# Batched causal attention, gated feed-forward layers and a decaying linear recurrence

A Trainium2 kernel in raw Bass, and a series of changes to it. Each change is traced through the code, then its result is given.

The kernel loads the weights once, then runs the loop `nc.Fori(0, NB)` over eight sequences of 1024 tokens; the code covers attention, feed-forward layers and a recurrence built up in `LEVELS` doubling steps. Each engine has its own program inside a block, and semaphores alone order one engine against another. Matmul results, other than those that `pv` puts in `PB[6]` and `PB[7]`, pass through a ring of six PSUM banks in the order of `PLAN`: the tensor engine counts finished groups in `filled`, and the scalar and vector engines count drained banks in `act_emptied` and `dve_emptied`. For attention, `q` and `k` are split into three bf16 parts in `spl`, which DMAs issued by the sync engine stack into `qst` and `kst`; `pt` later reuses the bytes of `spl`. In the recurrence the vector engine rescales `qd` and the Pool engine rescales `kk` in place at every level, between the tensor engine's `level` groups.

## The inputs

The reference program's inputs, by name, type and shape:

~~~text
L0_attn_a_x: float32 [8, 1024, 256]
L0_attn_a_Wq: float32 [256, 256]
L0_attn_a_Wk: float32 [256, 256]
L0_attn_a_Wv: float32 [256, 256]
L0_attn_a_Wo: float32 [256, 256]
L0_attn_b_maa_x: float32 [256]
L0_attn_b_maa_w: float32 [256]
L0_attn_b_maa_k: float32 [256]
L0_attn_b_maa_v: float32 [256]
L0_attn_b_maa_r: float32 [256]
L0_attn_b_maa_g: float32 [256]
L0_attn_b_maa_w1: float32 [256, 160]
L0_attn_b_maa_w2: float32 [5, 32, 256]
L0_attn_b_Wr: float32 [256, 256]
L0_attn_b_Wk: float32 [256, 256]
L0_attn_b_Wv: float32 [256, 256]
L0_attn_b_Wo: float32 [256, 256]
L0_attn_b_gate_w1: float32 [256, 64]
L0_attn_b_gate_w2: float32 [64, 256]
L0_attn_b_time_decay: float32 [256]
L0_attn_b_decay_w1: float32 [256, 64]
L0_attn_b_decay_w2: float32 [64, 256]
L0_attn_b_u: float32 [4, 64]
L0_attn_b_ln_g: float32 [256]
L0_attn_b_ln_b: float32 [256]
L0_ffn_w_gate: int32 [768, 256]
L0_ffn_w_up: int32 [768, 256]
L0_ffn_w_down: int32 [256, 768]
~~~

## The kernel

This version passes the check below. Parts that the changes do not touch are left out, as marked.

~~~python
import concourse.bass as bass
from concourse import mybir
from contextlib import ExitStack
NB, T, D = 8, 1024, 256
NT = T // 128
HALF = 512
NC = D // 128
NH, DH = 16, 16
HG = 4
NG = NH // HG
HID = 768
NM = HID // 128
DMIX, NMIX = 32, 5
DLOW = 64
WH = 64
NEG = -1.0e38
RING = 6
SPLIT_Q = [0, 0, 1, 1, 0, 2]
SPLIT_K = [0, 1, 0, 1, 2, 0]
AUG = DH * 6
MIX_ORDER = [0, 4, 3, 1, 2]
LEVELS = 7
def score_units():
    return [(j, f) for j in range(NT) for f in (0, 1) if 128 * j < HALF * (f + 1)]
def max_pieces():
    out = []
    for i in range(NT):
        out.append((i, 0, min(HALF, 128 * (i + 1)), i))
        if i >= 4:
            out.append((i, HALF, 128 * (i + 1) - HALF, NT + i - 4))
    return out
UNITS = score_units()
PIECES = max_pieces()
NPC = len(PIECES) * HG
LAG = 6
def psum_plan():
    p = []
    def add(kind, n, who):
        p.extend((kind, i, who) for i in range(n))
    def ffn(k):
        add(f"ln{k}", 4, "act")
        for f in (0, 1):
            for e in range(2 * NM):
                p.append((f"gu{k}", 2 * NM * f + e, "dve"))
                if f == 1 and e in (3, 7):
                    p.append((f"dn{k}", e // 4, "dve"))
        p.extend((f"dn{k}", i, "dve") for i in (2, 3))
# ... lines 48 to 68 left out
    for n in range(NMIX):
        p.extend(("mix", 4 * n + i, "dve") for i in range(4))
        for m in mixed[n]:
            add(*m)
    add("diag", 8, "dve")
    add("level", LEVELS * 4, "dve")
    add("kt", 4, "act")
    add("kv", 4, "dve")
# ... lines 77 to 81 left out
PLAN = psum_plan()
NTH = {(kind, i): n for n, (kind, i, _) in enumerate(PLAN)}
_seen = {"act": 0, "dve": 0}
RANK = []
for _, _, _who in PLAN:
    _seen[_who] += 1
    RANK.append(_seen[_who])
def build(nc, x_in, w_at, cs, b_vec, b_mat, ffn_w, consts, out, stop_after=None):
    f32, bf16, i32 = mybir.dt.float32, mybir.dt.bfloat16, mybir.dt.int32
    ALU, ACT, AX = mybir.AluOpType, mybir.ActivationFunctionType, mybir.AxisListType
    S8 = 1.0 / 127.0
    ctx = ExitStack()
    with ctx:
        def sb(name, shape, dt=f32):
            return ctx.enter_context(nc.sbuf_tensor(name, shape, dt))
        sems = []
        def sem(name):
            s = ctx.enter_context(nc.semaphore(name))
            sems.append(s)
            return s
# ... lines 102 to 135 left out
        ARENA = 27 * 1024
        arena = sb("arena", [128, ARENA])
        at = [0]
        def take(n, dt=f32, first=None):
            if first is not None:
                at[0] = first
            a = arena[:, at[0]:at[0] + n]
            at[0] += n
            assert at[0] <= ARENA, at[0]
            return a if dt == f32 else a.bitcast(dt)
        qst = take(8192, bf16, 0).rearrange("p (h t) -> p h t", h=NH)
        kst = take(8192, bf16).rearrange("p (h t) -> p h t", h=NH)
        ptf = take(6144)
        pt = ptf.rearrange("p (u h t) -> p u h t", u=3, h=HG)
        spl = ptf.bitcast(bf16).rearrange("p (m q s t) -> p m q s t", m=2, q=2, s=3)
        vp = take(4096).rearrange("p (i h d) -> p i h d", i=NT, h=NH)
        rden = take(1024).rearrange("p (f t) -> p f t", f=2)
# ... lines 153 to 156 left out
        def ct(a):
            return a.rearrange("p (c t) -> p c t", c=NC)
        xx_f = take(2048, f32, 0)
        xx, zT = ct(xx_f), ct(xx_f)
        xxx_f = take(2048)
        xxx, kn = ct(xxx_f), xxx_f.rearrange("p (c n i) -> p c n i", c=NC, n=NT)
        lora_f = take(2048)
        lora, S = ct(lora_f), lora_f[:, 0:1024].rearrange("p (c n j) -> p c n j", c=NC, n=NT)
        xf_f = take(4096)
        xf = xf_f.rearrange("p (b c t) -> p b c t", b=2, c=NC)
        A = xf_f.rearrange("p (c n h t) -> p c n h t", c=NC, n=NT, h=2)
        th = take(1024)
        wdec = ct(take(2048))
        kk = ct(take(2048))
        ku = ct(take(2048))
        tot = ct(take(2048))
        vt = take(2048).rearrange("p (i n) -> p i n", i=NT)
        gt = take(2048).rearrange("p (i n) -> p i n", i=NT)
        qd = take(4096).rearrange("p (c h t) -> p c h t", c=NC, h=2)
        PB = [ctx.enter_context(nc.psum_tensor(f"PB{i}", [128, 512], f32)) for i in range(8)]
        s_w = sem("weights_loaded")
        s_cast = sem("weights_cast")
        s_zero = sem("consts_zeroed")
        filled = sem("psum_filled")
        act_emptied = sem("act_emptied")
        dve_emptied = sem("dve_emptied")
        x_loaded = [sem(f"x_loaded{i}") for i in (0, 1)]
        arena_set = sem("arena_set")
        ln_stat = [sem(f"ln_stat{k}") for k in range(4)]
        ln_aggr = [sem(f"ln_aggr{k}") for k in range(4)]
        ln_eps = [sem(f"ln_eps{k}") for k in range(4)]
        ln_rstd = [sem(f"ln_rstd{k}") for k in range(4)]
        ln_out = [sem(f"ln_out{k}") for k in range(4)]
        resid = [sem(f"resid{k}") for k in range(4)]
        roped = sem("roped")
        hi_done = sem("hi_done")
        rem_done = sem("rem_done")
        mid_done = sem("mid_done")
        lo_done = sem("lo_done")
        stacked = [sem(f"stacked{m}") for m in (0, 1)]
        aug_chain = sem("aug_chain")
        aug_loaded = [sem(f"aug_loaded{g}") for g in range(NG)]
        pv_units = sem("pv_units")
        pv_copied = sem("pv_copied")
        attn_normed = sem("attn_normed")
        tanh_done = [sem("tanh_done1"), sem("tanh_done3")]
        gate_done = [sem("gate_done1"), sem("gate_done3")]
        xx_done = sem("xx_done")
        xxx_done = sem("xxx_done")
        mix_added = sem("mix_added")
        decay_exp = sem("decay_exp")
        qd_zeroed = sem("qd_zeroed")
        a_zeroed = sem("a_zeroed")
        ku_done = sem("ku_done")
        tot_done = sem("tot_done")
        q_updated = sem("q_updated")
        k_updated = sem("k_updated")
        s_zeroed = sem("s_zeroed")
        s_chain = sem("s_chain")
# ... lines 216 to 221 left out
        stored = sem("stored")
        emptied = {"act": act_emptied, "dve": dve_emptied}
        def bank(kind, i):
            return PB[NTH[kind, i] % RING]
        def wait_filled(eng, kind, i):
            eng.wait_ge(filled, NTH[kind, i] + 1)
        def wait_emptied(eng, kind, i):
            n = NTH[kind, i]
            eng.wait_ge(emptied[PLAN[n][2]], RANK[n])
        def wait_bank(eng, kind, i):
            n = NTH[kind, i] - RING
            if n >= 0:
                eng.wait_ge(emptied[PLAN[n][2]], RANK[n])
        with nc.Block() as block:
            @block.sync
            def _(sp):
                def load(dst, src):
                    sp.dma_start(dst, src).then_inc(s_w, 16)
                for k, w in enumerate(w_at[0:5]):
                    load(wqkv[:, :, D * k:D * k + D], w.rearrange("(c p) n -> p c n", p=128))
                sp.wait_ge(s_zero, 7)
                for h in range(NH):
                    load(wo[32 * (h % HG):32 * (h % HG) + DH, h // HG, :], w_at[5][DH * h:DH * h + DH, :])
                load(rope[:, 0, :], cs[0])
                load(rope[:, 1, :], cs[1])
# ... lines 247 to 249 left out
                for f in range(NMIX):
                    r = 32 * f if f < 4 else 96
                    load(mw2[r:r + 32, f, :], b_mat[5][f, :, :])
                load(low1[:, :, 0:DLOW], b_mat[6].rearrange("(c p) n -> p c n", p=128))
# ... lines 254 to 268 left out
            NLOAD = 5 + NH + 2 + 4 + 1 + NMIX + 4 + 1 + 2 + 5 + 3
            @block.gpsimd
            def _(pool):
                pool.memset(wo[:, :, :], 0.0).then_inc(s_zero, 1)
                pool.memset(mw2[:, :, :], 0.0).then_inc(s_zero, 1)
                pool.memset(low2[:, :, :], 0.0).then_inc(s_zero, 1)
                pool.memset(half_neg[:, :], -0.5).then_inc(s_zero, 1)
                pool.memset(xT[:, :, 0:1], 0.0).then_inc(s_zero, 1)
                pool.memset(arena[:, 10000:10001], 0.0).then_inc(s_zero, 1)
                pool.memset(augf[:, :], 0.0).then_inc(s_zero, 1)
            @block.vector
            def _(dve):
                dve.wait_ge(s_w, 16 * NLOAD)
                ai = arena[:, :].bitcast(i32)
                dve.tensor_copy(wgu[:, :, 0:HID], ai[:, 0:1536].rearrange("p (c n) -> p c n", c=NC))
                dve.tensor_copy(wgu[:, :, HID:2 * HID], ai[:, 1536:3072].rearrange("p (c n) -> p c n", c=NC))
                dve.tensor_copy(wd[:, :, :], ai[:, 3072:4608].rearrange("p (m n) -> p m n", m=NM))
                dve.tensor_copy(causal[:, :, :], arena[:, 8192:8448].rearrange("p (a n) -> p a n", a=2))
                dve.tensor_copy(identb[:, :], ident[:, :]).then_inc(s_cast, 1)
        with nc.Fori(0, NB) as b:
            with nc.Block() as block:
                @block.sync
                def _(sp):
                    xv = x_in[bass.ds(b, 1), :, :].rearrange("a (i p) c -> p (a i) c", p=128)
                    ov = out[bass.ds(b, 1), :, :].rearrange("a (i p) c -> p (a i) c", p=128)
                    for f in (0, 1):
                        sp.dma_start(xres[:, 4 * f:4 * f + 4, :], xv[:, 4 * f:4 * f + 4, :]).then_inc(x_loaded[f], 16)
                    for m in (0, 1):
                        for q in (0, 1):
                            sp.wait_ge(lo_done, 2 * (2 * m + q) + 2)
                            for h in range(8):
                                for blk in range(6):
                                    dst = (qst, kst)[q][DH * blk:DH * blk + DH, 8 * m + h, :]
                                    part = (SPLIT_Q, SPLIT_K)[q][blk]
                                    sp.dma_start(dst, spl[DH * h:DH * h + DH, m, q, part, :]).then_inc(stacked[m], 16)
                    for g in range(NG):
                        wait_emptied(sp, "aug", g)
                        for r in range(3):
                            sp.dma_start(qst[AUG + r:AUG + r + 1, HG * g:HG * g + HG, :],
                                         augT[32 * r:32 * r + 32, g % 2, :]).then_inc(aug_loaded[g], 16)
                    for f in (0, 1):
                        k = {1: 0, 2: 1, 3: 2}.get(stop_after, 3)
                        sp.wait_ge(resid[k], 2 * f + 2)
                        sp.dma_start(ov[:, 4 * f:4 * f + 4, :], xres[:, 4 * f:4 * f + 4, :]).then_inc(stored, 16)
                    sp.wait_ge(stored, 32)
                @block.gpsimd
                def _(pool):
                    pool.memset(vp[:, :, :, DH:2 * DH], 0.0).then_inc(arena_set, 1)
                    pool.wait_ge(arena_set, 1)
                    pool.memset(vp[:, :, :, DH:DH + 1], 1.0).then_inc(arena_set, 1)
                    pool.wait_ge(arena_set, 2)
                    pool.memset(kst[AUG:AUG + 3, :, :], 1.0).then_inc(arena_set, 1)
                    pool.wait_ge(arena_set, 3)
                    def ln_scale(k, f):
                        pool.wait_ge(ln_aggr[k], 4 * f + 4)
                        v = mv[:, 4 * f:4 * f + 4, 1:2].rearrange("p i a -> p (i a)")
                        pool.tensor_scalar(v, v, 1e-5, 1.0, ALU.add, ALU.mult).then_inc(ln_eps[k], 1)
                        pool.wait_ge(ln_eps[k], f + 1)
                        pool.tensor_tensor(rstd[:, 4 * f:4 * f + 4], v, half_neg[:, 0:4], ALU.pow).then_inc(ln_rstd[k], 1)
                    ln_scale(0, 0)
                    ln_scale(0, 1)
                    for e in range(8):
                        m, q, f = e // 4, e // 2 % 2, e % 2
                        pool.wait_ge(mid_done, e + 1)
                        cols = slice(HALF * f, HALF * f + HALF)
                        pool.tensor_tensor(spl[:, m, q, 2, cols].rearrange("p (a n) -> p a n", a=2), ta[e % 2],
                                           spl[:, m, q, 1, cols].rearrange("p (a n) -> p a n", a=2),
                                           ALU.subtract).then_inc(lo_done, 1)
                    for n in range(2 * NG):
# ... lines 338 to 355 left out
                    wait_emptied(pool, "w", 3)
                    src, at_, n = wdec, 0, 512
                    for l in range(LEVELS):
                        if l:
                            pool.wait_ge(tot_done, l)
                        dst = tot[:, :, at_:at_ + n]
                        s2 = src.rearrange("p c (n a) -> p c n a", a=2)
                        pool.tensor_tensor(dst, s2[:, :, :, 0], s2[:, :, :, 1], ALU.mult).then_inc(tot_done, 1)
                        src, at_, n = dst, at_ + n, n // 2
                    wait_filled(pool, "vb", 3)
                    pool.memset(A, 0.0).then_inc(a_zeroed, 1)
                    pool.memset(S[:, :, 0, :], 0.0).then_inc(s_zeroed, 1)
                    for l in range(LEVELS):
                        m = 1 << l
                        tm = wdec if l == 0 else tot[:, :, 1024 - 1024 // (m // 2) // 1:1024 - 1024 // m // 1 + 0]
                        for c in range(NC):
                            wait_filled(pool, "level", 4 * l + 2 * c + 1)
                            kv = kk[:, c, :].rearrange("p (n a m) -> p n a m", a=2, m=m)[:, :, 0, :]
                            w = tm[:, c, :].rearrange("p (n a) -> p n a", a=2)[:, :, 1:2].broadcast_to([128, 512 // m, m])
                            if l:
                                pool.wait_ge(k_updated, 2 * (l - 1) + c + 1)
                            pool.tensor_tensor(kv, kv, w, ALU.mult).then_inc(k_updated, 1)
                    for n in range(4):
                        pool.wait_ge(gn_aggr, 8 * n + 8)
                        v = gmv[:, n % 2, :, 1:2].rearrange("p i a -> p (i a)")
                        pool.tensor_scalar(v, v, 0.00064, 1.0, ALU.add, ALU.mult).then_inc(gn_eps, 1)
                        pool.wait_ge(gn_eps, n + 1)
                        pool.tensor_tensor(grs[:, n % 2, :], v, half_neg[:, :], ALU.pow).then_inc(gn_rstd, 1)
                        pool.wait_ge(gn_rstd, n + 1)
                        pool.wait_ge(gn_lng, n + 1)
                        z = xn[:, 2 * n:2 * n + 2, :]
                        zh = z.rearrange("p i (h j) -> p i h j", j=WH)
                        r = grs[:, n % 2, :].rearrange("p (i h a) -> p i h a", i=2, a=1).broadcast_to([128, 2, 4, WH])
                        pool.tensor_tensor(zh, zh, r, ALU.mult).then_inc(gn_chain, 1)
                        pool.wait_ge(gn_chain, 3 * n + 1)
                        pool.tensor_tensor(z, z, lng[:, 1:2, :].broadcast_to([128, 2, D]), ALU.add).then_inc(gn_chain, 1)
# ... lines 392 to 396 left out
                def _(act):
                    def copy_xT(k):
                        for n in range(4):
                            f, c = n // 2, n % 2
                            wait_filled(act, f"ln{k}", n)
                            act.activation(xT[:, c, 1 + HALF * f:1 + HALF * f + HALF], bank(f"ln{k}", n)[:, :],
                                           ACT.Copy).then_inc(act_emptied, 1)
                    copy_xT(0)
                    def mid(e):
                        act.wait_ge(rem_done, e + 1)
                        m, q, f = e // 4, e // 2 % 2, e % 2
                        act.activation(spl[:, m, q, 1, HALF * f:HALF * f + HALF].rearrange("p (a n) -> p a n", a=2),
                                       ta[e % 2], ACT.Copy).then_inc(mid_done, 1)
                    for e in range(8):
                        m, q, f = e // 4, e // 2 % 2, e % 2
                        act.wait_ge(roped, e + 1)
                        act.activation(spl[:, m, q, 0, HALF * f:HALF * f + HALF].rearrange("p (a n) -> p a n", a=2),
                                       ta[e % 2], ACT.Copy).then_inc(hi_done, 1)
                        if e:
# ... lines 416 to 418 left out
                    for n in range(4):
                        wait_filled(act, "v", n)
                        act.activation(vp[:, 2 * n:2 * n + 2, :, 0:DH],
                                       bank("v", n)[:, :].rearrange("p (i h d) -> p i h d", i=2, h=NH),
                                       ACT.Copy).then_inc(act_emptied, 1)
                    for g in range(NG):
                        for k in range(NPC):
                            u, h = k // HG, k % HG
                            j, f = UNITS[u]
                            n = HALF * (f + 1) - max(HALF * f, 128 * j)
                            U = g * len(UNITS) + u
                            wait_filled(act, "score", g * NPC + k)
                            if h == 0 and U >= 3:
                                act.wait_ge(pv_units, U - 2)
                            if U == 0 and h == 0:
                                act.wait_ge(stacked[1], 2 * 48 * 16)
                            act.activation(pt[:, U % 3, h, 0:n], bank("score", g * NPC + k)[:, 0:n], ACT.Exp,
                                           scale=DH ** -0.5).then_inc(act_emptied, 1)
                        act.wait_ge(pv_units, (g + 1) * len(UNITS))
                        for f in (0, 1):
                            act.activation(attn[:, 4 * f:4 * f + 4, g, :],
                                           PB[6 + f][:, :].rearrange("p (i t) -> p i t", i=4),
                                           ACT.Copy).then_inc(pv_copied, 1)
                    def ffn(k, s):
                        copy_xT(k)
                        for e in range(2 * NM):
                            wait_filled(act, f"gu{k}", 2 * e)
                            if e >= 2:
                                act.wait_ge(gate_done[s], e - 1)
                            act.activation(tb[:, e % 2, :], bank(f"gu{k}", 2 * e)[:, :], ACT.Tanh,
                                           scale=0.5 * S8).then_inc(tanh_done[s], 1)
# ... lines 450 to 500 left out
                def _(dve):
                    def ln_tile(k, i):
                        dve.bn_stats(stats[:, i, :], xres[:, i, :]).then_inc(ln_stat[k], 1)
                    def ln_half(k, f):
                        dve.wait_ge(ln_stat[k], 4 * f + 4)
                        for i in range(4 * f, 4 * f + 4):
                            dve.bn_aggr(mv[:, i, :], stats[:, i, :]).then_inc(ln_aggr[k], 1)
                        dve.wait_ge(ln_aggr[k], 4 * f + 4)
                        dve.wait_ge(ln_rstd[k], f + 1)
                        for i in range(4 * f, 4 * f + 4):
                            dve.tensor_scalar(xn[:, i, :], xres[:, i, :], mv[:, i, 0:1], rstd[:, i:i + 1],
                                              ALU.subtract, ALU.mult).then_inc(ln_out[k], 1)
                    def residual(kind, n, s, scale=None):
                        wait_filled(dve, kind, n)
                        a = xres[:, 2 * n:2 * n + 2, :].rearrange("p i c -> p (i c)")
                        if scale is None:
                            dve.tensor_tensor(a, bank(kind, n)[:, :], a, ALU.add).then_inc(dve_emptied, 1)
                        else:
                            dve.scalar_tensor_tensor(out=a, in0=bank(kind, n)[:, :], scalar=scale, in1=a,
                                                     op0=ALU.mult, op1=ALU.add).then_inc(dve_emptied, 1)
                        dve.wait_ge(dve_emptied, RANK[NTH[kind, n]])
                        dve.engine_nop().then_inc(resid[s], 1)
                        if s < 3:
# ... lines 524 to 532 left out
                    def rem(e):
                        m, q, f = e // 4, e // 2 % 2, e % 2
                        dve.wait_ge(hi_done, e + 1)
                        dve.tensor_tensor(ta[e % 2], ta[e % 2],
                                          spl[:, m, q, 0, HALF * f:HALF * f + HALF].rearrange("p (a n) -> p a n", a=2),
                                          ALU.subtract).then_inc(rem_done, 1)
                    for e in range(8):
# ... lines 540 to 542 left out
                        for r in (0, 1):
                            wait_filled(dve, "qk", 2 * e + r)
                            dve.tensor_tensor(ta[2 * r + e % 2],
                                              bank("qk", 2 * e + r)[:, :].rearrange("p (a n) -> p a n", a=2),
                                              rope[:, r, HALF * f:HALF * f + HALF].rearrange("p (a n) -> p a n", a=2),
                                              ALU.mult).then_inc(dve_emptied, 1)
                        dve.wait_ge(dve_emptied, RANK[NTH["qk", 2 * e + 1]])
                        dve.tensor_tensor(ta[e % 2], ta[e % 2], ta[2 + e % 2], ALU.add).then_inc(roped, 1)
                        if e:
                            rem(e - 1)
                    rem(7)
                    def max_piece(g, k):
                        h, (i, s0, n, col) = k // len(PIECES), PIECES[k % len(PIECES)]
                        wait_filled(dve, "max", g * NPC + k)
                        dve.reduce_max(mxp[:, g % 2, h, col:col + 1], bank("max", g * NPC + k)[:, 0:n],
                                       axis=AX.X).then_inc(dve_emptied, 1)
                    def den(n):
                        wait_filled(dve, "den", n)
                        if n >= 2:
                            dve.wait_ge(attn_normed, n - 1)
                        dve.reciprocal(rden[:, n % 2, :], bank("den", n)[:, :]).then_inc(dve_emptied, 1)
                    for g in range(NG):
                        for k in range(NPC):
                            max_piece(g, k)
                            if g >= 2 and k == 5:
                                den(2 * (g - 2))
                                den(2 * (g - 2) + 1)
                        dve.wait_ge(dve_emptied, RANK[NTH["max", g * NPC + NPC - 1]])
                        mg, af = mxp[:, g % 2, :, :], augf[:, :].rearrange("p (h i) -> p h i", h=HG)
                        dve.tensor_tensor(mg[:, :, 4:8], mg[:, :, 4:8], mg[:, :, 8:12], ALU.max).then_inc(aug_chain, 1)
# ... lines 573 to 584 left out
                        if g >= 2:
                            dve.wait_ge(aug_loaded[g - 2], 48)
                        dve.tensor_copy(augT[:, g % 2, :], bank("aug", g)[0:96, 0:64].bitcast(bf16)).then_inc(dve_emptied, 1)
                    den(2 * (NG - 2))
                    den(2 * (NG - 2) + 1)
# ... lines 590 to 593 left out
                    def ffn(k, s):
                        def down(n):
                            residual(f"dn{k}", n, k, 0.5 * S8 * S8 * S8)
                        for e in range(2 * NM):
# ... lines 598 to 600 left out
                            dve.scalar_tensor_tensor(out=u, in0=tb[:, e % 2, :], scalar=1.0,
                                                     in1=bank(f"gu{k}", 2 * e)[:, :], op0=ALU.add,
                                                     op1=ALU.mult).then_inc(dve_emptied, 1)
                            wait_filled(dve, f"gu{k}", 2 * e + 1)
                            dve.wait_ge(dve_emptied, RANK[NTH[f"gu{k}", 2 * e]])
                            dve.tensor_tensor(hT[:, m, HALF * f:HALF * f + HALF], bank(f"gu{k}", 2 * e + 1)[:, :], u,
                                              ALU.mult).then_inc(dve_emptied, 1)
                            dve.wait_ge(dve_emptied, RANK[NTH[f"gu{k}", 2 * e + 1]])
                            dve.engine_nop().then_inc(gate_done[s], 1)
                            if e in (NM + 1, NM + 3):
# ... lines 611 to 623 left out
                    for n in range(4 * NMIX):
# ... lines 625 to 634 left out
                        dve.scalar_tensor_tensor(out=xf[:, mi % 2, c, cols], in0=bank("mix", n)[:, :],
                                                 scalar=vec[:, 1 + fi, c:c + 1], in1=xx[:, c, cols],
                                                 op0=ALU.add, op1=ALU.mult).then_inc(dve_emptied, 1)
                    for c in range(NC):
                        wait_emptied(dve, "k", 2 + c)
                        dve.tensor_scalar(ku[:, c, :], kk[:, c, :], vec[:, 7, c:c + 1], None, ALU.mult).then_inc(ku_done, 1)
                    dve.wait_ge(a_zeroed, 1)
                    for n in range(8):
                        c, q = n // 4, n % 4
                        wait_filled(dve, "diag", n)
                        a = A[:, c, 2 * q:2 * q + 2, :, :].rearrange("p n h t -> p (n h) t")
                        dve.copy_predicated(a, dmask[:, :].rearrange("p (a t) -> p a t", a=1).broadcast_to([128, 4, 128]),
                                            bank("diag", n)[:, :].rearrange("p (a t) -> p a t", a=4)).then_inc(dve_emptied, 1)
                    dve.wait_ge(tot_done, LEVELS)
                    for l in range(LEVELS):
                        m = 1 << l
                        tm = wdec if l == 0 else tot[:, :, 1024 - 1024 // (m // 2):1024 - 1024 // m]
                        for c in range(NC):
                            for q in (0, 1):
                                n = 4 * l + 2 * c + q
                                wait_filled(dve, "level", n)
                                dve.wait_ge(dve_emptied, RANK[NTH["level", n - 4] if l else NTH["diag", 7]])
                                a = A[:, c, 4 * q:4 * q + 4, :, :].rearrange("p n h (b s m) -> p (n h) b s m", s=2, m=m)[:, :, :, 1, :]
                                mk = lmask[:, l:l + 1, :].broadcast_to([128, 8, 64]).rearrange("p a (b m) -> p a b m", m=m)
                                dve.copy_predicated(a, mk, bank("level", n)[:, :].rearrange("p (a b m) -> p a b m", a=8, m=m)
                                                    ).then_inc(dve_emptied, 1)
                            for h in (0, 1):
                                p = slice(64 * h, 64 * h + 64)
                                qv = qd[p, c, h, :].rearrange("p (n s m) -> p n s m", s=2, m=m)[:, :, 1, :]
                                w = tm[p, c, :].rearrange("p (n s) -> p n s", s=2)[:, :, 0:1].broadcast_to([64, 512 // m, m])
                                if l:
                                    dve.wait_ge(q_updated, 4 * (l - 1) + 2 * c + h + 1)
                                dve.tensor_tensor(qv, qv, w, ALU.mult).then_inc(q_updated, 1)
                    dve.wait_ge(s_zeroed, 1)
                    steps = 0
                    for c in range(NC):
                        for ch in range(NT - 1):
                            n = 2 * c + ch // 4
                            if ch % 4 == 0:
                                wait_filled(dve, "kv", n)
                            last = None
                            for h in (0, 1):
                                p = slice(64 * h, 64 * h + 64)
                                kv = bank("kv", n)[p, 128 * (ch % 4) + 64 * h:128 * (ch % 4) + 64 * h + 64]
                                last = dve.scalar_tensor_tensor(out=S[p, c, ch + 1, :], in0=S[p, c, ch, :],
                                                                scalar=tot[p, c, 1008 + ch:1009 + ch], in1=kv,
                                                                op0=ALU.mult, op1=ALU.add)
# ... lines 682 to 684 left out
                            if ch in (3, NT - 2):
                                dve.engine_nop().then_inc(dve_emptied, 1)
                    for n in range(4):
                        wait_filled(dve, "y", n)
# ... lines 689 to 698 left out
                        dve.tensor_tensor(z.rearrange("p i (h j) -> p i h j", j=WH),
                                          bank("y", n)[:, :].rearrange("p (i h j) -> p i h j", i=2, j=WH),
                                          gmv[:, n % 2, :, 0:1].rearrange("p (i h) a -> p i h a", i=2).broadcast_to([128, 2, 4, WH]),
                                          ALU.subtract).then_inc(dve_emptied, 1)
                        dve.wait_ge(dve_emptied, RANK[NTH["y", n]])
                        dve.tensor_tensor(z, z, lng[:, 0:1, :].broadcast_to([128, 2, D]), ALU.mult).then_inc(gn_lng, 1)
                    for n in range(4):
# ... lines 706 to 708 left out
                def _(pe):
                    mm = pe.matmul
                    def transpose_x(k):
                        for n in range(4):
                            f, c = n // 2, n % 2
                            wait_bank(pe, f"ln{k}", n)
                            for j in range(4):
                                i = 4 * f + j
                                pe.wait_ge(ln_out[k], i + 1)
                                last = pe.transpose(bank(f"ln{k}", n)[:, 128 * j:128 * j + 128],
                                                    xn[:, i, 128 * c:128 * c + 128], ident[:, :])
                            last.then_inc(filled, 1)
                    def xcols(c, f):
                        return xT[:, c, 1 + HALF * f:1 + HALF * f + HALF]
                    def xtile(c, i):
                        return xT[:, c, 1 + 128 * i:1 + 128 * i + 128]
# ... lines 725 to 736 left out
                    def v_item(n):
                        wait_bank(pe, "v", n)
                        for a in (0, 1):
                            for c in range(NC):
                                last = mm(bank("v", n)[:, D * a:D * a + D], xtile(c, 2 * n + a), wqkv[:, c, 4 * D:5 * D],
                                          start=(c == 0), stop=(c == NC - 1))
                        last.then_inc(filled, 1)
                    def max_item(g, k):
                        h, (i, s0, n, col) = g * HG + k // len(PIECES), PIECES[k % len(PIECES)]
                        wait_bank(pe, "max", g * NPC + k)
                        ps = bank("max", g * NPC + k)
                        diag = s0 + n == 128 * (i + 1)
                        last = mm(ps[:, 0:n], qst[0:AUG, h, 128 * i:128 * i + 128], kst[0:AUG, h, s0:s0 + n],
                                  start=True, stop=not diag)
                        if diag:
                            last = mm(ps[:, n - 128:n], identb[:, :], causal[:, 0, :], start=False, stop=True)
                        last.then_inc(filled, 1)
                    def score_item(g, k):
# ... lines 755 to 759 left out
                        ps = bank("score", g * NPC + k)
                        diag = t0 == 128 * j
                        last = mm(ps[:, 0:n], kst[0:AUG + 3, h, 128 * j:128 * j + 128], qst[0:AUG + 3, h, t0:t0 + n],
                                  start=True, stop=not diag)
                        if diag:
                            last = mm(ps[:, 0:128], identb[:, :], causal[:, 1, :], start=False, stop=True)
                        last.then_inc(filled, 1)
                    def pv(g, u):
                        j, f = UNITS[u]
                        t0 = max(HALF * f, 128 * j)
                        n = HALF * (f + 1) - t0
                        U = g * len(UNITS) + u
                        wait_emptied(pe, "score", g * NPC + HG * u + HG - 1)
                        if j == 0 and g:
                            pe.wait_ge(pv_copied, 2 * g)
                        for h in range(HG):
                            last = mm(PB[6 + f][32 * h:32 * h + 32, t0 - HALF * f:HALF], vp[:, j, g * HG + h, :],
                                      pt[:, U % 3, h, 0:n], start=(j == 0), stop=(j == 4 * f + 3))
                        last.then_inc(pv_units, 1)
                    def den_item(n):
                        pe.wait_ge(pv_copied, n + 1)
                        wait_bank(pe, "den", n)
                        mm(bank("den", n)[:, :].rearrange("p (i t) -> p i t", i=4), denrow[:, :],
                           attn[:, 4 * (n % 2):4 * (n % 2) + 4, n // 2, :], start=True, stop=True).then_inc(filled, 1)
                    pe.wait_ge(arena_set, 3)
                    for s in range(NG + 1):
                        if s in (0, 2):
                            pe.wait_ge(stacked[s // 2], 2 * 48 * 16)
                        if s >= 1:
                            pe.wait_ge(aug_loaded[s - 1], 48)
                        for k in range(NPC + LAG):
                            if s < NG and k < NPC:
                                max_item(s, k)
                            if s == 0 and k < 24 and k % 6 == 5:
                                v_item(k // 6)
                            if s >= 2 and k == 5:
                                den_item(2 * (s - 2))
                                den_item(2 * (s - 2) + 1)
                            if s >= 1 and k >= LAG:
                                score_item(s - 1, k - LAG)
                                if (k - LAG) % HG == HG - 1 and (k - LAG) // HG >= 2:
                                    pv(s - 1, (k - LAG) // HG - 2)
                        if s >= 1:
# ... lines 803 to 821 left out
                        def down(n):
                            if n % 2 == 0:
                                wait_emptied(pe, f"gu{k}", 2 * NM * (n // 2) + 2 * NM - 1)
                            wait_bank(pe, f"dn{k}", n)
                            for a in (0, 1):
                                for m in range(NM):
                                    i = 2 * n + a
                                    last = mm(bank(f"dn{k}", n)[:, D * a:D * a + D], hT[:, m, 128 * i:128 * i + 128],
                                              wd[:, m, :], start=(m == 0), stop=(m == NM - 1))
                            last.then_inc(filled, 1)
# ... lines 832 to 856 left out
                    def hidden(kind, r, w0, slot, n0):
                        for f in (0, 1):
                            pe.wait_ge(mix_added, 4 * n0 + 2 * f + 2)
                            wait_bank(pe, kind, f)
                            for c in range(NC):
                                last = mm(bank(kind, f)[r:r + 64, :], low1[:, c, w0:w0 + DLOW],
                                          xf[:, slot, c, HALF * f:HALF * f + HALF], start=(c == 0), stop=(c == NC - 1))
                            last.then_inc(filled, 1)
                    def channel_major(kind, w0, slot, n0):
                        for n in range(4):
                            co, f = n % 2, n // 2
                            pe.wait_ge(mix_added, 4 * n0 + 2 * f + 2)
                            wait_bank(pe, kind, n)
                            for c in range(NC):
                                last = mm(bank(kind, n)[:, :], bm[:, c, w0 + 128 * co:w0 + 128 * co + 128],
                                          xf[:, slot, c, HALF * f:HALF * f + HALF], start=(c == 0), stop=(c == NC - 1))
                            last.then_inc(filled, 1)
# ... lines 874 to 911 left out
                    for n in range(8):
                        c, q = n // 4, n % 4
                        pe.wait_ge(ku_done, c + 1)
                        wait_bank(pe, "diag", n)
                        for a in (0, 1):
                            ch = 2 * q + a
                            last = mm(bank("diag", n)[:, 256 * a:256 * a + 256].rearrange("p (h t) -> p h t", h=2),
                                      ku[:, c, 128 * ch:128 * ch + 128], qd[:, c, :, 128 * ch:128 * ch + 128],
                                      start=True, stop=True)
                        last.then_inc(filled, 1)
                    for l in range(LEVELS):
                        m = 1 << l
                        for c in range(NC):
                            for q in (0, 1):
                                n = 4 * l + 2 * c + q
                                if l:
                                    pe.wait_ge(q_updated, 4 * (l - 1) + 2 * c + 2)
                                    pe.wait_ge(k_updated, 2 * (l - 1) + c + 1)
                                wait_bank(pe, "level", n)
                                for a in range(4):
                                    ch = 4 * q + a
# ... lines 933 to 936 left out
                    for n in range(4):
                        c = n // 2
                        pe.wait_ge(k_updated, 2 * (LEVELS - 1) + c + 1)
                        wait_bank(pe, "kt", n)
                        for a in range(4):
# ... lines 942 to 945 left out
                    for n in range(4):
# ... lines 947 to 953 left out
                        last.then_inc(filled, 1)
                    wait_emptied(pe, "level", LEVELS * 4 - 1)
                    pe.wait_ge(q_updated, 4 * LEVELS)
                    wait_emptied(pe, "kv", 3)
                    for n in range(4):
# ... lines 959 to 988 left out
STOP = None
def kernel(**inputs):
# ... lines 991 to 1010 left out
    arrays["cos"] = np.tile(cos, (128 // DH, 1)).astype(np.float32)
    arrays["sin"] = np.tile(sin, (128 // DH, 1)).astype(np.float32)
# ... lines 1013 to 1023 left out
    d = {k: nc.dram_tensor(k, v.shape, mybir.dt.from_np(v.dtype), kind="ExternalInput").ap() for k, v in arrays.items()}
    out = nc.dram_tensor("out", (NB, T, D), mybir.dt.float32, kind="ExternalOutput").ap()
# ... lines 1026 to 1031 left out
~~~

## The check

Each version is built for the chip and then run in the instruction-level simulator with its race detector on. The run must end, and the outputs must be finite and agree with the reference within bounds. A version can fail by a data race (a PSUM bank conflict among them), a semaphore race, a deadlock, NaN or inf, wrong values, a read of memory that it has not written, or a refusal by the build. The simulator fills memory that was never written with NaN and refuses most reads of bytes that still belong to an earlier tile.

## Change 1, to the kernel above

~~~diff
--- before.py
+++ after.py
@@ -662,8 +662,6 @@
                                 p = slice(64 * h, 64 * h + 64)
                                 qv = qd[p, c, h, :].rearrange("p (n s m) -> p n s m", s=2, m=m)[:, :, 1, :]
                                 w = tm[p, c, :].rearrange("p (n s) -> p n s", s=2)[:, :, 0:1].broadcast_to([64, 512 // m, m])
-                                if l:
-                                    dve.wait_ge(q_updated, 4 * (l - 1) + 2 * c + h + 1)
                                 dve.tensor_tensor(qv, qv, w, ALU.mult).then_inc(q_updated, 1)
                     dve.wait_ge(s_zeroed, 1)
                     steps = 0
~~~

The change drops the vector engine's wait on `q_updated` before each level's in-place multiply of `qd`. Two things are to be checked: whether `wait_filled(dve, "level", n)`, through the tensor engine's own wait on `q_updated`, orders each multiply after the previous level's write of the same `qd` half, and whether every matmul reading `qd` at a level has finished before that level's multiply rewrites it.

The tensor engine issues each `level` group with `l` above 0 behind `pe.wait_ge(q_updated, 4 * (l - 1) + 2 * c + 2)`. Only the vector engine's multiplies raise `q_updated`, four per level and two per `c`. That count therefore means that both `h` multiplies of level `l - 1` for this `c` have completed. The vector engine reaches its multiply after `wait_filled(dve, "level", n)`, which cannot pass until a group issued behind that wait has finished. The removed count was `4 * (l - 1) + 2 * c + h + 1`. At `l` = 1 and `c` = 0 it asked for 1 and 2, and the tensor engine has already seen 2.

For one `l` and `c`, the groups `q` = 0 and 1 take `ch = 4 * q + a` through all eight chunks. The vector engine waits for both groups before its `h` loop, and matmuls complete in program order, so every read of this half at this level is over. The next level's reads of the same half stand behind `q_updated` at `4 * l + 2 * c + 2`, after both multiplies.

Verdict: it passes the check.

Result: the version passed the check.

## Change 2, to the kernel above

~~~diff
--- before.py
+++ after.py
@@ -372,8 +372,6 @@
                             wait_filled(pool, "level", 4 * l + 2 * c + 1)
                             kv = kk[:, c, :].rearrange("p (n a m) -> p n a m", a=2, m=m)[:, :, 0, :]
                             w = tm[:, c, :].rearrange("p (n a) -> p n a", a=2)[:, :, 1:2].broadcast_to([128, 512 // m, m])
-                            if l:
-                                pool.wait_ge(k_updated, 2 * (l - 1) + c + 1)
                             pool.tensor_tensor(kv, kv, w, ALU.mult).then_inc(k_updated, 1)
                     for n in range(4):
                         pool.wait_ge(gn_aggr, 8 * n + 8)
~~~

The change drops the Pool engine's wait on `k_updated` before each level's in-place multiply of `kk`. Two things are to be checked: whether `wait_filled(pool, "level", 4 * l + 2 * c + 1)` implies that the previous level's multiply of the same `kk[:, c, :]` has landed, and whether the `level` matmuls reading that `kk` half are complete before it is rewritten.

`k_updated` rises by one per Pool multiply, two per level, so level `l - 1` for a given `c` brings it to `2 * (l - 1) + c + 1`. The tensor engine holds `pe.wait_ge(k_updated, 2 * (l - 1) + c + 1)` in front of both groups of that `c` at level `l`. Pool's `wait_filled(pool, "level", 4 * l + 2 * c + 1)` passes only after the second of them. The removed wait asked for the same number; at `l` = 3 and `c` = 1 both are 6. The GPSIMD page of the Trainium skill states that a Pool instruction completes only when all eight cores are done and the writes have landed, so the count stands for a landed `kk`.

The groups with `q` = 0 and 1 cover chunks 0 to 7 through `ch = 4 * q + a`. Pool waits for index `4 * l + 2 * c + 1`, the later one, and matmuls complete in program order, so the earlier group is finished too. No `level` matmul still reads that half of `kk` when it is rewritten.

Verdict: it passes the check.

Result: the version passed the check.

## Change 3, on top of change 1

~~~diff
--- before.py
+++ after.py
@@ -372,8 +372,6 @@
                             wait_filled(pool, "level", 4 * l + 2 * c + 1)
                             kv = kk[:, c, :].rearrange("p (n a m) -> p n a m", a=2, m=m)[:, :, 0, :]
                             w = tm[:, c, :].rearrange("p (n a) -> p n a", a=2)[:, :, 1:2].broadcast_to([128, 512 // m, m])
-                            if l:
-                                pool.wait_ge(k_updated, 2 * (l - 1) + c + 1)
                             pool.tensor_tensor(kv, kv, w, ALU.mult).then_inc(k_updated, 1)
                     for n in range(4):
                         pool.wait_ge(gn_aggr, 8 * n + 8)
@@ -653,7 +651,6 @@
                             for q in (0, 1):
                                 n = 4 * l + 2 * c + q
                                 wait_filled(dve, "level", n)
-                                dve.wait_ge(dve_emptied, RANK[NTH["level", n - 4] if l else NTH["diag", 7]])
                                 a = A[:, c, 4 * q:4 * q + 4, :, :].rearrange("p n h (b s m) -> p (n h) b s m", s=2, m=m)[:, :, :, 1, :]
                                 mk = lmask[:, l:l + 1, :].broadcast_to([128, 8, 64]).rearrange("p a (b m) -> p a b m", m=m)
                                 dve.copy_predicated(a, mk, bank("level", n)[:, :].rearrange("p (a b m) -> p a b m", a=8, m=m)
~~~

The change drops Pool's wait on `k_updated` before multiplying `kk` and the vector engine's wait on `dve_emptied` before each `level` copy into `A`. Two things are to be checked: whether each `level` copy stays ordered after the earlier `diag` or `level` copy into the same part of `A`, and whether `filled` orders each `kk` multiply after the previous level's.

`PLAN` places eight `diag` entries directly before the `level` entries, and `wait_bank` looks back `RING` = 6 entries. Before `level` 2 the tensor engine therefore awaits the emptying of `diag` 4. Without the removed line, `wait_filled(dve, "level", 2)` orders the vector engine only through `diag` 4. `level` 2 is `l` = 0, `c` = 1, `q` = 0 and writes into `A[:, 1, 0:4]`. `diag` 4 wrote `A[:, 1, 0:2]`, and `diag` 5 wrote `A[:, 1, 2:4]`. The second of these writes has no semaphore between it and the `level` copy. `level` 0 and 1 get by: they need `diag` 1 and 3, and their look-back reaches `diag` 2 and 3.

For `kk`, the tensor engine's `pe.wait_ge(k_updated, 2 * (l - 1) + c + 1)` carries the removed count into `filled`, so that order holds.

Six vector instructions lie between `diag` 5 and `level` 2. The VectorE page of the Trainium skill reports that one intervening instruction removed the stale reads it measured, so the broken rule here is the detector's. The two writes of `A` remain unordered by any semaphore.

Verdict: it fails with a data race.

Result: the version failed with a data race.

~~~text
RaceCondition: Single-core race (core 0)
WRITE(arena) without proper synchronization with prior op WRITE(arena) which is DVE instruction #425, but this WRITE is only synchronized with DVE instructions through #424.
Prior Instruction I-2082 : DVE CopyPredicated wait:S[psum_filled]>=514 out=[dt.float32@arena_set+8704:[[27648, 128], [1, 512]]] in=[dt.int32@dmask_set:[[128, 128], [0, 4], [1, 128]], dt.float32@PB3_set:[[512, 128], [1, 512]]]  update:S[dve_emptied]++1
Current Instruction I-2095 : DVE CopyPredicated wait:S[psum_filled]>=519 out=[dt.float32@arena_set+8193:[[27648, 128], [2, 512]]] in=[dt.int32@lmask_set:[[448, 128], [0, 8], [1, 64]], dt.float32@PB2_set:[[512, 128], [1, 512]]]  update:S[dve_emptied]++1
~~~

## Change 4, to the kernel above

~~~diff
--- before.py
+++ after.py
@@ -784,7 +784,7 @@
                     pe.wait_ge(arena_set, 3)
                     for s in range(NG + 1):
                         if s in (0, 2):
-                            pe.wait_ge(stacked[s // 2], 2 * 48 * 16)
+                            pe.wait_ge(stacked[s // 2], 2 * 6 * 16)
                         if s >= 1:
                             pe.wait_ge(aug_loaded[s - 1], 48)
                         for k in range(NPC + LAG):
~~~

The change lowers the tensor engine's waits on `stacked[0]` and `stacked[1]` from 1536 to 192, leaving the DMAs as they were. Two things are to be checked: whether 192 on `stacked[0]` guarantees all the `qst` and `kst` rows that the first `max_item` calls read, and whether the scalar engine's wait on `stacked[1]` orders the loads of heads 8 to 15 before their reads at `s == 2`.

`stacked[0]` receives 2 x 8 x 6 = 96 increments of 16, that is 1536, and the DMA loops are unchanged. Loads for `q` = 0, into `qst`, come first, 48 of them; those into `kst` follow a further wait on `lo_done`. The tensor engine's wait at `s == 0` asks for 192, the worth of twelve loads, and `max_item(0, 0)` reads 96 rows each of `qst` and `kst`. DMAs in flight finish engine by engine and in no fixed order, so several different sets of loads can bring the semaphore to 192. Even the first twelve in order cover only heads 0 and 1 of `qst` and no row of `kst`.

For heads 8 to 15, the scalar engine still waits for `2 * 48 * 16` on `stacked[1]` before its first `pt` write. At `s` = 1, `pv(0, 0)` waits for `score` 3 to be emptied, which follows that wait. So the tensor engine is behind all 1536 when `max_item(2, 0)` reads head 8.

Nothing comparable stands before the first `max_item`, which can read rows that have not landed.

Verdict: it fails with a semaphore race.

Result: the version failed with a semaphore race.

~~~text
SemaphoreRace: PE (I-2613) waits for semaphore $138 stacked0 >= 192, which can be met by SP (I-163) (incremented it to 16), SP (I-164) (incremented it to 32), SP (I-165) (incremented it to 48), SP (I-166) (incremented it to 64), SP (I-167) (incremented it to 80), SP (I-168) (incremented it to 96), SP (I-169) (incremented it to 112), SP (I-170) (incremented it to 128), SP (I-171) (incremented it to 144), SP (I-172) (incremented it to 160), SP (I-173) (incremented it to 176), SP (I-174) (incremented it to 192) and also by SP (I-166) (incremented it to 64), SP (I-167) (incremented it to 80), SP (I-168) (incremented it to 96), SP (I-169) (incremented it to 112), SP (I-170) (incremented it to 128), SP (I-171) (incremented it to 144), SP (I-172) (incremented it to 160), SP (I-173) (incremented it to 176), SP (I-174) (incremented it to 192), SP (I-175) (incremented it to 208), SP (I-176) (incremented it to 224), SP (I-177) (incremented it to 240): on hardware the wait may pass after either.
~~~

## Change 5, on top of change 2

~~~diff
--- before.py
+++ after.py
@@ -660,8 +660,6 @@
                                 p = slice(64 * h, 64 * h + 64)
                                 qv = qd[p, c, h, :].rearrange("p (n s m) -> p n s m", s=2, m=m)[:, :, 1, :]
                                 w = tm[p, c, :].rearrange("p (n s) -> p n s", s=2)[:, :, 0:1].broadcast_to([64, 512 // m, m])
-                                if l:
-                                    dve.wait_ge(q_updated, 4 * (l - 1) + 2 * c + h + 1)
                                 dve.tensor_tensor(qv, qv, w, ALU.mult).then_inc(q_updated, 1)
                     dve.wait_ge(s_zeroed, 1)
                     steps = 0
~~~

The change drops the vector engine's wait on `q_updated` before each level's multiply of `qd`, where Pool's wait on `k_updated` is already gone. Two things are to be checked: whether `filled` for `level` orders each `qd` multiply after the previous level's write, for both `h`, and whether the tensor engine's remaining waits on `q_updated` and `k_updated` carry both orders without the removed waits.

At level `l` the vector engine passes `wait_filled(dve, "level", n)` for `n` = `4 * l + 2 * c` and `4 * l + 2 * c + 1` before its `h` loop. With `l` above 0, each of those groups was issued behind `pe.wait_ge(q_updated, 4 * (l - 1) + 2 * c + 2)`. With two multiplies per `c` and four per level, that number includes `h` = 0 and `h` = 1 of level `l - 1`. At `l` = 6 and `c` = 1 it is 24, all the multiplies of levels 0 to 5.

The tensor engine keeps its second wait as well, `pe.wait_ge(k_updated, 2 * (l - 1) + c + 1)`, which at `l` = 6 and `c` = 1 is 12, all of Pool's multiplies in levels 0 to 5. `filled` therefore carries both orders, one to each engine. The reads are closed too: `q` = 0 and 1 cover eight chunks, matmuls complete in program order, and both engines wait for index `4 * l + 2 * c + 1`. Neither `qd` nor `kk` is rewritten under a reader or ahead of its own previous write.

Verdict: it passes the check.

Result: the version passed the check.
